# A change to a kernel

A Trainium2 kernel in raw Bass. Each change is traced through the code before it is run; then its result is given, and at the end why.

## The inputs

The reference program's inputs, by name, type and shape:

~~~text
x: float32 [8, 128, 512]
itok_B_2_6: int32 [8]
L0_cond_W_gate: float32 [1376, 512]
L0_cond_W_up: float32 [1376, 512]
L0_cond_W_down: float32 [512, 1376]
L0_cond_A_gate: float32 [1, 16, 16, 512]
L0_cond_B_gate: float32 [1, 16, 1376, 16]
L0_cond_A_up: float32 [1, 16, 16, 512]
L0_cond_B_up: float32 [1, 16, 1376, 16]
L0_cond_A_down: float32 [1, 16, 16, 1376]
L0_cond_B_down: float32 [1, 16, 512, 16]
L0_ffn_weight_q: int32 [512, 512]
L0_ffn_scale: float32 [512, 4]
L0_ffn_zero_point: float32 [512, 4]
L0_ffn_bias: float32 [512]
~~~

## The kernel

This version passes the check below. Parts that the changes do not touch are left out, as marked.

~~~python
from contextlib import ExitStack
import concourse.bass as bass
from concourse import mybir
F32 = mybir.dt.float32
F32R = mybir.dt.float32r
I32 = mybir.dt.int32
ALU = mybir.AluOpType
ACT = mybir.ActivationFunctionType
P = 128
Q = 32
NB, T, H, F, R = 8, 128, 512, 1376, 16
NT = NB * T
HALF = NT // 2
KT = H // P
FB = F // Q
FT = -(-FB // 4)
FQ = FT * Q
F3 = 3 * FQ
LAST = F - F3
NL = LAST // Q
KL = 3 * Q
# ... lines 22 to 28 stand in the diff
    gu_a = (a_gate, a_up)
    gu_b = (b_gate, b_up)
    x_flat = x.rearrange("b t h -> (b t) h")
    out_flat = out.rearrange("b t h -> (b t) h")
    idx_row = idx.rearrange("(a b) -> a b", a=1)
    with ExitStack() as ctx:
        size = 212736
        arena = ctx.enter_context(nc.sbuf_tensor("arena", [P, size // 4], F32))
        base = nc.sbuf_base - size
        base = (base + 31) // 32 * 32
# ... lines 39 to 44 left out
        def at(name, place, shape, dt=F32, plus=0):
            return nc.alloc_sbuf_tensor_at(name, shape, dt, offset=places[place] + plus)
# ... lines 47 to 61 left out
        xt_hi = at("xt_hi", "tokens", [P, KT, NT], F32R)
        xt_lo = at("xt_lo", "tokens", [P, KT, NT], F32R, KT * NT * 4)
        dt_hi = at("dt_hi", "tokens", [P, KT, NT], F32R)
        dt_lo = at("dt_lo", "tokens", [P, KT, NT], F32R, KT * NT * 4)
# ... lines 66 to 81 stand in the diff
        w_lo = at("w_lo", "wring", [P, 2, 2, KT, P], F32R, 2 * 2 * KT * P * 4)
        silu = at("silu", "temps", [P, 2, HALF])
        actf = at("actf", "temps", [P, 2, HALF], F32, 2 * HALF * 4)
        b_tr = at("b_tr", "by", [P, 2, 4 * FQ])
        b_hi = at("b_hi", "bhl", [P, 2, P], F32R)
        b_lo = at("b_lo", "bhl", [P, 2, P], F32R, 2 * P * 4)
        b_stack = at("b_stack", "sring", [P, 2, PAIRS, 2, P], F32R)
        ad_tr = at("ad_tr", "ady", [P, PAIRS, FT, Q])
        ad_parts = at("ad_parts", "adring", [P, 2, 2, 2, 2, Q], F32R)
        t_stack = at("t_stack", "tstack", [P, 2, NT], F32R)
        bd_tr = at("bd_tr", "tstack", [P, PAIRS, KT, P])
        bd_in = at("bd_in", "wd0", [P, PAIRS, 2, 4, KT * R])
        t_val = at("t_val", "wd0", [P, 2, PT], F32, 8192)
        t_hi = at("t_hi", "wd0", [P, 2, PT], F32R, 8192 + 2048)
        t_lo = at("t_lo", "wd0", [P, 2, PT], F32R, 8192 + 4096)
        mask = at("mask_t", "mask", [P, PT])
# ... lines 98 to 112 left out
        scale_t = at("scale_t", "sz", [P, 16])
        zero_t = at("zero_t", "sz", [P, 16], F32, 64)
        bias_t = at("bias_t", "bhl", [P, H])
        res = at("res", "wx", [P, 4, H])
        def bank(name):
            return ctx.enter_context(nc.psum_tensor(name, [P, HALF], F32))
        gate_ps = [bank(f"gate_ps{h}") for h in range(2)]
# ... lines 120 to 144 stand in the diff
        t_done, t_hied, t_loed = sem("t_done"), sem("t_hied"), sem("t_loed")
        bank_read = sem("bank_read")
        unit_done = sem("unit_done")
        silu_done, act_done, act_hied, act_loed = (sem(n) for n in ("silu_done", "act_done", "act_hied", "act_loed"))
        td_used = sem("td_used")
        td_done, td_copied, td_summed, td_masked, td_hied, td_loed = (
            sem(n) for n in ("td_done", "td_copied", "td_summed", "td_masked", "td_hied", "td_loed"))
        wd_tred, wd_hied, wd_loed = sem("wd_tred"), sem("wd_hied"), sem("wd_loed")
        down_done, down_hied = sem("down_done"), sem("down_hied")
        wq_zeroed, wq_scaled = sem("wq_zeroed"), sem("wq_scaled")
        wq_tred, wq_hied, wq_loed = sem("wq_tred"), sem("wq_hied"), sem("wq_loed")
# ... lines 156 to 239 stand in the diff
                    sp.wait_ge(wd_tred, t)
                for q in range(4):
                    n = FQ if q < 3 else LAST
                    sp.dma_start(wd_in[q * Q:(q + 1) * Q, :, 0:n],
                                 wd_rows[:, :, q * FQ:q * FQ + n]).then_inc(wd_landed, 16)
            load_wd(0)
            load_wd(1)
            sp.wait_ge(act_loed, 2 * FT)
# ... lines 248 to 253 stand in the diff
                    sp.wait_ge(out_stored[n % 4], 16 * (n // 4))
                sp.dma_start(res[:, n % 4, :], x_flat[n * P:(n + 1) * P, :]).then_inc(res_landed[n % 4], 16)
            for n in range(4):
# ... lines 257 to 259 left out
            for n in range(NB):
                sp.wait_ge(y_added, n + 1)
                sp.dma_start(out_flat[n * P:(n + 1) * P, :], res[:, n % 4, :]).then_inc(out_stored[n % 4], 16)
                if n + 4 < NB:
                    load_res(n + 4)
            for s in range(4):
# ... lines 266 to 318 stand in the diff
                last.then_inc(ad_hied, 1)
            def evacuate(j):
                for h in range(2):
                    act.wait_ge(unit_done, j * 2 + (h + 1))
                    nc.scalar.activation(silu[:, h, :], gate_ps[h][:, :], ACT.Silu).then_inc(silu_done, 1)
                    act.wait_ge(act_done, j * 2 + (h + 1))
                    nc.scalar.copy(act_hi[:, j, h * HALF:(h + 1) * HALF], actf[:, h, :]).then_inc(act_hied, 1)
            def evacuate_last():
                j = FT - 1
                for h in range(2):
                    act.wait_ge(unit_done, 2 * j + h + 1)
# ... lines 330 to 373 stand in the diff
                s = t % 2
                nc.scalar.copy(wl_hi[s][3 * Q:P, :, :], bd_tr[3 * Q:P, :, t, :])
# ... lines 376 to 385 stand in the diff
                    act.wait_ge(td_loed, 1)
                for p in range(2):
                    cols = slice(p * PT, (p + 1) * PT)
                    nc.scalar.copy(td_a[3 * Q:P, cols], td_ps[h][2 * p * Q:(2 * p + 1) * Q, cols])
                    last = nc.scalar.copy(td_b[3 * Q:P, cols], td_ps[h][(2 * p + 1) * Q:(2 * p + 2) * Q, cols])
# ... lines 391 to 400 left out
            for t in range(KT):
                act.wait_ge(wq_tred, t + 1)
                nc.scalar.copy(wq_hi[:, t, :], wq_tr[:, t % 2, :]).then_inc(wq_hied, 1)
            down_part(KT - 1)
# ... lines 405 to 429 stand in the diff
                    dve.wait_ge(w_hied, j * 2 + (g + 1))
# ... lines 431 to 445 stand in the diff
                                        ad_tr[0:rows, :, j, :].rearrange("p (h a) r -> p h a r", h=2),
                                        ad_parts[0:rows, slot, :, :, 0, :].bitcast(F32), SUB).then_inc(ad_loed, 1)
            def evacuate(j, rows=P):
                for h in range(2):
                    dve.wait_ge(silu_done, j * 2 + (h + 1))
                    nc.vector.tensor_tensor(actf[0:rows, h, :], up_ps[h][0:rows, :], silu[0:rows, h, :],
                                            ALU.mult).then_inc(act_done, 1)
                    dve.wait_ge(act_hied, j * 2 + (h + 1))
                    cols = slice(h * HALF, (h + 1) * HALF)
                    nc.vector.tensor_tensor(act_lo[0:rows, j, cols], actf[0:rows, h, :],
                                            act_hi[0:rows, j, cols].bitcast(F32), SUB).then_inc(act_loed, 1)
            def t_mask(h):
                dve.wait_ge(t_done, h + 1)
                for p in range(2):
                    rows = slice(2 * p * Q, 2 * (p + 1) * Q)
                    last = nc.vector.tensor_tensor(t_val[rows, h, :], t_ps[h][rows, p * PT:(p + 1) * PT],
                                                   mask[rows, :], ALU.mult)
                last.then_inc(bank_read, 1)
            def t_part(h):
# ... lines 465 to 526 stand in the diff
                if t:
                    dve.wait_ge(wd_loed, t)
                if t == 1:
# ... lines 530 to 538 left out
            def wd_part(t):
                s = t % 2
                dve.wait_ge(wd_hied, t + 1)
                nc.vector.tensor_tensor(wl_lo[s][KL:P, :, :], bd_tr[KL:P, :, t, :],
                                        wl_hi[s][KL:P, :, :].bitcast(F32), SUB)
                nc.vector.tensor_tensor(wl_lo[s][0:KL, :, :], wd_tr[0:KL, FT - 1:FT, :].broadcast_to([KL, PAIRS, P]),
# ... lines 545 to 554 stand in the diff
                dve.wait_ge(td_summed, h + 1)
                for p in range(2):
                    cols = slice(p * PT, (p + 1) * PT)
                    last = nc.vector.tensor_tensor(td_a[KL:P, cols], td_a[KL:P, cols], mask[KL:P, :], ALU.mult)
# ... lines 559 to 589 left out
            for n in range(NB):
                dve.wait_ge(y_done, n + 1)
                dve.wait_ge(biased, n + 1)
                nc.vector.tensor_tensor(res[:, n % 4, :], y_ps[n % 4][:, :], res[:, n % 4, :], ALU.add).then_inc(y_added, 1)
        @block.tensor
# ... lines 595 to 605 stand in the diff
                    for k in range(KT):
                        last = mm(t_ps[h][:, :], w[:, k, 2 * h:2 * h + 2, :, :], v[:, k, cols],
# ... lines 608 to 637 stand in the diff
                pe.wait_ge(ad_loed, j + 1)
                cols = slice(h * HALF, (h + 1) * HALF)
                w = ad_parts[0:rows, slot, h, :, :, :]
                mm(td_ps[h][:, :], w, act_hi[0:rows, j, cols], start=first, stop=False, skip_group_check=True)
                last = mm(td_ps[h][:, :], w, act_lo[0:rows, j, cols], start=False, stop=last_tile,
                          skip_group_check=True)
                if last_tile:
# ... lines 645 to 672 stand in the diff
            with pe.Fori(0, KT // 2) as i:
                for s in range(2):
# ... lines 675 to 723 left out
~~~

## The check

Each version is built for the chip and then run in the instruction-level simulator with its race detector on. The run must end, and the outputs must be finite and agree with the reference within bounds. A version can fail by a data race, a semaphore race, a deadlock, NaN or inf, wrong values, a read of memory that it has not written, or a refusal by the build. The simulator fills memory that was never written with NaN and refuses most reads of bytes that still belong to an earlier tile.

## Change 1, to the kernel above

~~~diff
--- before.py
+++ after.py
@@ -22,7 +22,7 @@
 PAIRS = NB // 2
 PT = 2 * T
 LORA_SCALE = 0.5
-PROLOGUE_TILES = 2
+PROLOGUE_TILES = 3
 def adaln_ffn(nc, x, idx, w_gate, w_up, w_down, a_gate, b_gate, a_up, b_up, a_down, b_down,
               wq, scale, zero_point, bias, out):
     gu_w = (w_gate, w_up)
@@ -66,16 +66,23 @@
         act_hi = at("act_hi", "act", [P, FT, NT], F32R)
         act_lo = at("act_lo", "act", [P, FT, NT], F32R, FT * NT * 4)
         early = 2 * NT * 4
-        x_in = at("x_in", "act", [P, NT // Q, P], F32, early)
-        x_tr = at("x_tr", "act", [P, KT, NT], F32, early + 16384)
-        a_in = at("a_in", "act", [P, 2, H], F32, early + 32768)
+        x_in = at("x_in", "act", [P, NB, H], F32, early)
+        a_in = at("a_in", "act", [P, 2, H], F32, early + 16384)
+        w_first = at("w_first", "act", [P, 2, H], F32, early + 20480)
+        ad_rows = at("ad_rows", "act", [P, F], F32, early + 24576)
+        ident = at("ident", "act", [P, P], F32, early + 30208)
+        idx_all = at("idx_all", "act", [P, NB], I32, early + 30720)
+        row_off = at("row_off", "act", [P, NB], F32, early + 30752)
+        own = at("own", "act", [P, NB], F32, early + 30784)
+        row_all = at("row_all", "act", [P, NB], F32, early + 30816)
+        row_own = at("row_own", "act", [P, NB], F32, early + 30848)
+        row_sum = at("row_sum", "act", [P, 1], F32, early + 30912)
+        row_id = at("row_id", "act", [P, 1], mybir.dt.uint32, early + 30880)
         low = FT * NT * 4 + early
         b_in = at("b_in", "act", [P, 2, 2, FB * R], F32, low)
         a_hi = at("a_hi", "act", [P, KT, PAIRS, 2, Q], F32R, low + 11264)
         a_lo = at("a_lo", "act", [P, KT, PAIRS, 2, Q], F32R, low + 11264 + 4096)
         ad_in = at("ad_in", "act", [P, PAIRS, FQ], F32, low + 11264 + 8192)
-        ident = at("ident", "act", [P, P], F32, low + 11264 + 8192 + 5632)
-        a_perm = at("a_perm", "act", [P, 2, KT, P], F32, low + 11264 + 8192 + 5632 + 512)
         w_in = at("w_in", "wx", [P, 2, 2, 4, P])
         w_tr = at("w_tr", "wy", [P, 2, KT, P])
         w_hi = at("w_hi", "wring", [P, 2, 2, KT, P], F32R)
@@ -120,25 +127,35 @@
         up_ps = [bank(f"up_ps{h}") for h in range(2)]
         td_ps = [bank(f"td_ps{h}") for h in range(2)]
         down_ps = [bank(f"down_ps{h}") for h in range(2)]
-        a_ps = td_ps
+        x_ps = [gate_ps + up_ps, [gate_ps[1], up_ps[1]] + td_ps]
+        w_ps = td_ps
+        a_ps = down_ps
         t_ps = down_ps
         y_ps = gate_ps + up_ps
         def sem(name):
             return ctx.enter_context(nc.semaphore(name))
         x_landed = [sem(f"x_landed{c}") for c in range(4)]
+        first_landed = [sem(f"first_landed{g}") for g in range(2)]
         w_landed = [sem(f"w_landed{s}") for s in range(2)]
-        a_landed, b_landed, ad_landed, bd_landed = (sem(n + "_landed") for n in ("a", "b", "ad", "bd"))
-        stack_landed = [sem(f"stack_landed{s}") for s in range(2)]
-        t_landed = [sem(f"t_landed{h}") for h in range(2)]
+        up_landed = [sem(f"up_landed{s}") for s in range(2)]
+        a_landed = [sem(f"a_landed{g}") for g in range(2)]
+        b_landed = [sem(f"b_landed{g}") for g in range(2)]
+        ad_landed, bd_landed = (sem(n + "_landed") for n in ("ad", "bd"))
+        idx_landed = sem("idx_landed")
+        rows_made = sem("rows_made")
         wd_landed, wq_landed, sz_landed, bias_landed = (sem(n) for n in ("wd_l", "wq_l", "sz_l", "bias_l"))
         res_landed = [sem(f"res_landed{s}") for s in range(4)]
         out_stored = [sem(f"out_stored{s}") for s in range(4)]
         consts = sem("consts")
+        ident_made = sem("ident_made")
         mask_made = sem("mask_made")
         x_tred, x_hied, x_loed = sem("x_tred"), sem("x_hied"), sem("x_loed")
-        a_permuted = sem("a_permuted")
+        first_tred = sem("first_tred")
+        stack_hied, stack_loed = sem("stack_hied"), sem("stack_loed")
+        ts_hied, ts_loed = sem("ts_hied"), sem("ts_loed")
         a_tred, a_hied, a_loed = sem("a_tred"), sem("a_hied"), sem("a_loed")
         w_tred, w_hied, w_loed = sem("w_tred"), sem("w_hied"), sem("w_loed")
+        ad_moved = sem("ad_moved")
         b_tred, b_hied, b_loed = sem("b_tred"), sem("b_hied"), sem("b_loed")
         ad_tred, ad_hied, ad_loed = sem("ad_tred"), sem("ad_hied"), sem("ad_loed")
         bd_tred = sem("bd_tred")
@@ -156,84 +173,67 @@
         biased = sem("biased")
         y_done, y_added = sem("y_done"), sem("y_added")
         block = ctx.enter_context(nc.Block())
-        W_DMAS = 2 * 4 * 2
-        W_LAST_DMAS = 2 * 4
-        STACK_DMAS = PAIRS * 3
-        T_DMAS = 2 * 2 * 3
+        W_LOAD = 4 * 2 * 16
+        W_LAST = 4 * 16
+        B_LOAD = NB * 2 * 16
         def peeled(j):
-            return j, j // 2 + 1, j % 2
+            return j, (j + 1) // 2, j % 2
         def in_loop(i, step):
-            return i * 2 + PROLOGUE_TILES + step, i + 2 + step // 2, step % 2
-        ROUNDS = (FT - 1 - PROLOGUE_TILES) // 2
+            first = PROLOGUE_TILES + step
+            return i * 2 + first, i + (first + 1) // 2, first % 2
+        ROUNDS = (FT - 2 - PROLOGUE_TILES) // 2
+        def load_w(eng, landed, g, j, slot, last=False):
+            three = gu_w[g][0:F3, :].rearrange("(a r j) (q c) -> q r a j c", a=3, r=Q, q=4)
+            four = gu_w[g][F3:F, :].rearrange("(r j) (q c) -> q r j c", r=Q, q=4)
+            for q in range(4):
+                rows = slice(q * Q, (q + 1) * Q)
+                eng.dma_start(w_in[rows, slot, g, 0:3, :], three[q, :, :, j, :]).then_inc(landed[slot], 16)
+                if not last:
+                    eng.dma_start(w_in[rows, slot, g, 3, :], four[q, :, j, :]).then_inc(landed[slot], 16)
+        def load_b(eng, g, ids):
+            for b in range(NB):
+                rows = slice(b // 2 * Q, (b // 2 + 1) * Q)
+                src = gu_b[g][0, ids[b]]
+                eng.dma_start(b_in[rows, g, b % 2, 0:3 * FT * R].rearrange("p (q c) -> p q c", q=3),
+                              src[0:F3, :].rearrange("(q r j) c -> r q (j c)", q=3, r=Q)).then_inc(b_landed[g], 16)
+                eng.dma_start(b_in[rows, g, b % 2, 3 * FT * R:FB * R],
+                              src[F3:F, :].rearrange("(r j) c -> r (j c)", r=Q)).then_inc(b_landed[g], 16)
         @block.sync
         def _(sp):
             def load_x(c):
-                rows = x_flat[c * PT:(c + 1) * PT, :].rearrange("(b r) (q c) -> q r b c", r=Q, q=4)
-                for q in range(4):
-                    sp.dma_start(x_in[q * Q:(q + 1) * Q, c * 8:(c + 1) * 8, :], rows[q]).then_inc(x_landed[c], 16)
-            def load_w(j, slot, last=False):
-                for g in range(2):
-                    three = gu_w[g][0:F3, :].rearrange("(a r j) (q c) -> q r a j c", a=3, r=Q, q=4)
-                    four = gu_w[g][F3:F, :].rearrange("(r j) (q c) -> q r j c", r=Q, q=4)
-                    for q in range(4):
-                        rows = slice(q * Q, (q + 1) * Q)
-                        sp.dma_start(w_in[rows, slot, g, 0:3, :], three[q, :, :, j, :]).then_inc(w_landed[slot], 16)
-                        if not last:
-                            sp.dma_start(w_in[rows, slot, g, 3, :], four[q, :, j, :]).then_inc(w_landed[slot], 16)
-            def move_stack(tile):
-                j, use, slot = tile
-                sp.wait_ge(b_loed, j + 1)
-                for p in range(PAIRS):
-                    for s, src in enumerate((b_hi, b_hi, b_lo)):
-                        sp.dma_start(b_stack[s * Q:(s + 1) * Q, slot, p, :, :].bitcast(F32),
-                                     src[p * Q:(p + 1) * Q, :, :].bitcast(F32)).then_inc(stack_landed[slot], 16)
-            def move_t(h):
-                sp.wait_ge(t_loed, h + 1)
-                for p in range(2):
-                    for g in range(2):
-                        for s, src in enumerate((t_hi, t_lo, t_hi)):
-                            rows = slice((2 * p + g) * Q, (2 * p + g + 1) * Q)
-                            cols = slice(h * HALF + p * PT, h * HALF + (p + 1) * PT)
-                            sp.dma_start(t_stack[s * Q:(s + 1) * Q, g, cols].bitcast(F32),
-                                         src[rows, h, :].bitcast(F32)).then_inc(t_landed[h], 16)
+                sp.dma_start(x_in[:, 2 * c:2 * c + 2, :], x[2 * c:2 * c + 2].rearrange("b t h -> t b h")
+                             ).then_inc(x_landed[c], 16)
+            def load_first(g):
+                sp.dma_start(w_first[0:KL, g, :], gu_w[g][0:F3, :].rearrange("(m j) h -> m j h", j=FT)[:, 0, :]
+                             ).then_inc(first_landed[g], 16)
+                sp.dma_start(w_first[KL:P, g, :], gu_w[g][F3:F, :].rearrange("(m j) h -> m j h", j=NL)[:, 0, :]
+                             ).then_inc(first_landed[g], 16)
             load_x(0)
-            load_w(0, 0)
+            load_first(0)
             load_x(1)
+            load_first(1)
             load_x(2)
             load_x(3)
-            load_w(1, 1)
             ids = [sp.value_load(idx_row[0:1, b:b + 1], min_val=0, max_val=R - 1) for b in range(NB)]
-            for b in range(NB):
-                rows = slice(b % 2 * R, b % 2 * R + R)
-                for q in range(4):
-                    n = FQ if q < 3 else LAST
-                    sp.dma_start(ad_in[q * Q + b % 2 * R:q * Q + b % 2 * R + R, b // 2, 0:n],
-                                 a_down[0, ids[b], :, q * FQ:q * FQ + n]).then_inc(ad_landed, 16)
-            move_t(0)
-            move_stack(peeled(0))
-            move_t(1)
-            for b in range(NB):
-                sp.dma_start(bd_in[3 * Q:P, b // 2, b % 2, :, :],
-                             b_down[0, ids[b]].rearrange("(q r t) c -> r q (t c)", q=4, r=Q)).then_inc(bd_landed, 16)
-            for q in range(4):
-                for src, dst in ((scale, scale_t), (zero_point, zero_t)):
-                    sp.dma_start(dst[q * Q:(q + 1) * Q, :], src.rearrange("(b r) g -> g r b", r=Q)[q],
-                                 allow_slow_non_contiguous=True).then_inc(sz_landed, 16)
-            def period(tile, after):
-                j, use, slot = tile
-                sp.wait_ge(w_tred, j * 2 + 2)
-                load_w(j + 2, slot)
-                move_stack(after)
-            for j in range(PROLOGUE_TILES):
-                period(peeled(j), peeled(j + 1))
+            load_b(sp, 0, ids)
+            load_w(sp, w_landed, 0, 1, 1)
+            load_w(sp, w_landed, 1, 1, 1)
+            load_w(sp, w_landed, 0, 2, 0)
+            load_w(sp, w_landed, 1, 2, 0)
+            def period(tile):
+                j, use, slot = tile
+                sp.wait_ge(w_tred, j * 2)
+                load_w(sp, w_landed, 0, j + 2, slot)
+            for j in range(1, PROLOGUE_TILES):
+                period(peeled(j))
             with sp.Fori(0, ROUNDS - 1) as i:
                 for step in range(2):
-                    period(in_loop(i, step), in_loop(i, step + 1))
-            period_j = FT - 3
-            sp.wait_ge(w_tred, 2 * period_j + 2)
-            load_w(FT - 1, period_j % 2, last=True)
-            move_stack(peeled(FT - 2))
-            move_stack(peeled(FT - 1))
+                    period(in_loop(i, step))
+            period(peeled(FT - 4))
+            sp.wait_ge(w_tred, 2 * (FT - 3))
+            load_w(sp, w_landed, 0, FT - 1, (FT - 1) % 2, last=True)
+            sp.wait_ge(b_loed, FT)
+            sp.wait_ge(stack_hied, FT)
             def load_wd(t):
                 wd_rows = w_down.rearrange("(q r t) f -> t r q f", q=4, r=Q)[t]
                 if t:
@@ -248,6 +248,7 @@
             for q in range(4):
                 sp.dma_start(wq_int[q * Q:(q + 1) * Q, :, :],
                              wq.rearrange("(b r) (q c) -> q r b c", r=Q, q=4)[q]).then_inc(wq_landed, 16)
+            sp.wait_ge(stack_loed, FT)
             sp.dma_start(bias_t[:, :], bias.rearrange("(a n) -> a n", a=1).broadcast_to([P, H])).then_inc(bias_landed, 16)
             def load_res(n):
                 if n >= 4:
@@ -266,53 +267,88 @@
                 sp.wait_ge(out_stored[s], 16 * (NB // 4))
         @block.gpsimd
         def _(pool):
+            pool.dma_start(idx_all[:, :], idx_row.broadcast_to([P, NB])).then_inc(idx_landed, 16)
             nc.gpsimd.memset(ident[:, :], 0.0).then_inc(consts, 1)
+            nc.gpsimd.memset(own[:, :], 1.0).then_inc(consts, 1)
             nc.gpsimd.memset(mask[0:Q, :], LORA_SCALE).then_inc(consts, 1)
-            pool.wait_ge(consts, 2)
+            pool.wait_ge(consts, 3)
             nc.gpsimd.affine_select(out=ident[:, :], in_=ident[:, :], compare_op=ALU.not_equal, fill=1.0, base=0,
-                                    pattern=[[-1, P]], channel_multiplier=1).then_inc(consts, 1)
+                                    pattern=[[-1, P]], channel_multiplier=1).then_inc(ident_made, 1)
+            nc.gpsimd.affine_select(out=own[:, :], in_=own[:, :], compare_op=ALU.is_ge, fill=0.0, base=0,
+                                    pattern=[[-R, NB]], channel_multiplier=1).then_inc(consts, 1)
+            pool.wait_ge(consts, 4)
+            nc.gpsimd.affine_select(out=own[:, :], in_=own[:, :], compare_op=ALU.is_ge, fill=0.0, base=R - 1,
+                                    pattern=[[R, NB]], channel_multiplier=-1).then_inc(consts, 1)
+            nc.gpsimd.iota(row_off[:, :], pattern=[[-R, NB]], base=0, channel_multiplier=1,
+                           allow_small_or_imprecise_dtypes=True).then_inc(consts, 1)
             nc.gpsimd.affine_select(out=mask[0:Q, 0:T], in_=mask[0:Q, 0:T], compare_op=ALU.is_ge, fill=0.0,
                                     base=R - 1, pattern=[[0, T]], channel_multiplier=-1).then_inc(consts, 1)
             nc.gpsimd.affine_select(out=mask[0:Q, T:PT], in_=mask[0:Q, T:PT], compare_op=ALU.is_ge, fill=0.0,
                                     base=-R, pattern=[[0, T]], channel_multiplier=1).then_inc(consts, 1)
+            ids = [pool.value_load(idx_row[0:1, b:b + 1], min_val=0, max_val=R - 1) for b in range(NB)]
+            pool.wait_ge(rows_made, 4)
+            for table, dst, landed in ((a_gate, a_in[:, 0, :], a_landed[0]), (a_up, a_in[:, 1, :], a_landed[1]),
+                                       (a_down, ad_rows[:, :], ad_landed)):
+                pool.indirect_dma_start(
+                    out=dst, out_offset=None, in_=table.rearrange("l a r n -> (l a r) n"),
+                    in_offset=bass.IndirectOffsetOnAxis(ap=row_id[:, 0:1], axis=0)).then_inc(landed, 16)
+            load_b(pool, 1, ids)
+            for b in range(NB):
+                pool.dma_start(bd_in[3 * Q:P, b // 2, b % 2, :, :],
+                               b_down[0, ids[b]].rearrange("(q r t) c -> r q (t c)", q=4, r=Q)).then_inc(bd_landed, 16)
+            def period(tile):
+                j, use, slot = tile
+                pool.wait_ge(w_tred, j * 2)
+                load_w(pool, up_landed, 1, j + 2, slot)
+            for j in range(1, PROLOGUE_TILES):
+                period(peeled(j))
+            with pool.Fori(0, ROUNDS - 1) as i:
+                for step in range(2):
+                    period(in_loop(i, step))
+            period(peeled(FT - 4))
+            pool.wait_ge(w_tred, 2 * (FT - 3))
+            load_w(pool, up_landed, 1, FT - 1, (FT - 1) % 2, last=True)
+            for q in range(4):
+                for src, dst in ((scale, scale_t), (zero_point, zero_t)):
+                    pool.dma_start(dst[q * Q:(q + 1) * Q, :], src.rearrange("(b r) g -> g r b", r=Q)[q],
+                                   allow_slow_non_contiguous=True).then_inc(sz_landed, 16)
             pool.wait_ge(bias_landed, 16)
             for n in range(NB):
                 pool.wait_ge(res_landed[n % 4], 16 * (n // 4 + 1))
                 nc.gpsimd.tensor_tensor(res[:, n % 4, :], res[:, n % 4, :], bias_t[:, :], ALU.add).then_inc(biased, 1)
         @block.scalar
         def _(act):
-            ids = [act.value_load(idx_row[0:1, b:b + 1], min_val=0, max_val=R - 1) for b in range(NB)]
-            for g in range(2):
-                for b in range(NB):
-                    act.dma_start(a_in[b * R:(b + 1) * R, g, :], gu_a[g][0, ids[b]]).then_inc(a_landed, 16)
-            for b in range(NB):
-                rows = slice(b // 2 * Q, (b // 2 + 1) * Q)
+            def x_part(h):
+                for k in range(KT):
+                    act.wait_ge(x_tred, KT * h + k + 1)
+                    nc.scalar.copy(xt_hi[:, k, h * HALF:(h + 1) * HALF], x_ps[h][k][:, :]).then_inc(x_hied, 1)
+            def w_part(tile, quads=4):
+                j, use, slot = tile
                 for g in range(2):
-                    src = gu_b[g][0, ids[b]]
-                    act.dma_start(b_in[rows, g, b % 2, 0:3 * FT * R].rearrange("p (q c) -> p q c", q=3),
-                                  src[0:F3, :].rearrange("(q r j) c -> r q (j c)", q=3, r=Q)).then_inc(b_landed, 16)
-                    act.dma_start(b_in[rows, g, b % 2, 3 * FT * R:FB * R],
-                                  src[F3:F, :].rearrange("(r j) c -> r (j c)", r=Q)).then_inc(b_landed, 16)
-            def x_part(c):
-                act.wait_ge(x_tred, c + 1)
-                cols = slice(c * PT, (c + 1) * PT)
-                nc.scalar.copy(xt_hi[:, :, cols], x_tr[:, :, cols]).then_inc(x_hied, 1)
-            def w_part(tile, quads=4):
-                j, use, slot = tile
-                for g in range(2):
-                    act.wait_ge(w_tred, j * 2 + (g + 1))
+                    act.wait_ge(w_tred, j * 2 + (g - 1))
                     nc.scalar.copy(w_hi[:, slot, g, :, 0:quads * Q], w_tr[:, g, :, 0:quads * Q]).then_inc(w_hied, 1)
-            def b_part(j, quads=4):
-                src = b_tr[:, :, :].rearrange("p g (q j r) -> p g q j r", q=4, j=FT) if quads == 4 else None
-                if quads == 4:
-                    src = src[:, :, :, j, :]
+            def b_part(tile, quads=4):
+                j, use, slot = tile
+                m = quads * Q
+                src = b_tr[:, :, 0:quads * FQ].rearrange("p g (q j r) -> p g q j r", q=quads, j=FT)[:, :, :, j, :]
+                def by_quad(ap):
+                    return ap.rearrange("p g (q r) -> p g q r", q=quads)
+                nc.scalar.copy(by_quad(b_hi[:, :, 0:m]), src).then_inc(b_hied, 1)
+                for p in range(PAIRS):
+                    for s in range(2):
+                        last = nc.scalar.copy(by_quad(b_stack[s * Q:(s + 1) * Q, slot, p, :, 0:m]),
+                                              src[p * Q:(p + 1) * Q])
+                last.then_inc(stack_hied, 1)
+            def t_part(h):
+                act.wait_ge(bank_read, h + 1)
+                nc.scalar.copy(t_hi[:, h, :], t_val[:, h, :]).then_inc(t_hied, 1)
+                for p in range(2):
                     for g in range(2):
-                        last = nc.scalar.copy(b_hi[:, g, :].rearrange("p (q r) -> p q r", q=4), src[:, g])
-                else:
-                    src = b_tr[:, :, 0:F3].rearrange("p g (q j r) -> p g q j r", q=3, j=FT)[:, :, :, j, :]
-                    for g in range(2):
-                        last = nc.scalar.copy(b_hi[:, g, 0:KL].rearrange("p (q r) -> p q r", q=3), src[:, g])
-                last.then_inc(b_hied, 1)
+                        for s in (0, 2):
+                            last = nc.scalar.copy(
+                                t_stack[s * Q:(s + 1) * Q, g, h * HALF + p * PT:h * HALF + (p + 1) * PT],
+                                t_val[(2 * p + g) * Q:(2 * p + g + 1) * Q, h, :])
+                last.then_inc(ts_hied, 1)
             def ad_part(j, slot, rows=P):
                 last = nc.scalar.copy(ad_parts[0:rows, slot, :, :, 0, :],
                                       ad_tr[0:rows, :, j, :].rearrange("p (h a) r -> p h a r", h=2))
@@ -330,44 +366,38 @@
                     nc.scalar.activation(silu[0:KL, h, :], gate_ps[h][0:KL, :], ACT.Silu).then_inc(silu_done, 1)
                     act.wait_ge(act_done, 2 * j + h + 1)
                     nc.scalar.copy(act_hi[0:KL, j, h * HALF:(h + 1) * HALF], actf[0:KL, h, :]).then_inc(act_hied, 1)
-            act.wait_ge(a_landed, 2 * NB * 16)
+            x_part(0)
             for g in range(2):
-                nc.scalar.copy(a_perm[:, g, :, :].rearrange("p k (q r) -> p q k r", q=4),
-                               a_in[:, g, :].rearrange("p (q k r) -> p q k r", q=4, k=KT)).then_inc(a_permuted, 1)
-            x_part(0)
+                act.wait_ge(first_tred, g + 1)
+                nc.scalar.copy(w_hi[:, 0, g, :, :], w_ps[g][:, :].rearrange("p (k m) -> p k m", k=KT)
+                               ).then_inc(w_hied, 1)
             x_part(1)
-            w_part(peeled(0))
             for g in range(2):
                 act.wait_ge(a_tred, g + 1)
                 nc.scalar.copy(a_hi[:, :, :, g, :],
                                a_ps[g][:, :].rearrange("p (k a c) -> p k a c", k=KT, a=PAIRS)).then_inc(a_hied, 1)
-            act.wait_ge(bank_read, 1)
-            nc.scalar.copy(t_hi[:, 0, :], t_val[:, 0, :]).then_inc(t_hied, 1)
+            t_part(0)
+            t_part(1)
             act.wait_ge(b_tred, 2)
-            b_part(0)
-            x_part(2)
-            x_part(3)
-            act.wait_ge(bank_read, 2)
-            nc.scalar.copy(t_hi[:, 1, :], t_val[:, 1, :]).then_inc(t_hied, 1)
-            act.wait_ge(ad_tred, 1)
+            b_part(peeled(0))
             def period(tile, after, quads=4):
                 j, use, slot = tile
-                nj, nuse, nslot = after
-                if not isinstance(j, int) or j >= 2:
-                    act.wait_ge(td_used, j - 1)
-                ad_part(j, slot)
                 if not isinstance(j, int) or j >= 1:
                     act.wait_ge(unit_done, j * 2)
                 w_part(after, quads)
-                act.wait_ge(stack_landed[slot], use * (16 * STACK_DMAS))
-                b_part(nj, quads)
+                b_part(after, quads)
+                if not isinstance(j, int) or j >= 1:
+                    if isinstance(j, int) and j == 1:
+                        act.wait_ge(ad_tred, 1)
+                    if not isinstance(j, int) or j >= 3:
+                        act.wait_ge(td_used, j - 2)
+                    ad_part(j - 1, 1 - slot)
                 evacuate(j)
             for j in range(PROLOGUE_TILES):
                 period(peeled(j), peeled(j + 1))
-            with act.Fori(0, ROUNDS - 1) as i:
+            with act.Fori(0, ROUNDS) as i:
                 for step in range(2):
                     period(in_loop(i, step), in_loop(i, step + 1))
-            period(peeled(FT - 3), peeled(FT - 2))
             period(peeled(FT - 2), peeled(FT - 1), 3)
             def wd_part(t):
                 act.wait_ge(wd_tred, t + 1)
@@ -376,10 +406,12 @@
                 nc.scalar.copy(wl_hi[s][0:KL, :, :],
                                wd_tr[0:KL, FT - 1:FT, :].broadcast_to([KL, PAIRS, P]))
                 nc.scalar.copy(wd_hi[s][:, :, :], wd_tr[:, 0:FT - 1, :]).then_inc(wd_hied, 1)
+            act.wait_ge(td_used, FT - 3)
+            ad_part(FT - 2, (FT - 2) % 2)
+            wd_part(0)
+            evacuate_last()
             act.wait_ge(td_used, FT - 2)
             ad_part(FT - 1, (FT - 1) % 2, KL)
-            wd_part(0)
-            evacuate_last()
             for h in range(2):
                 act.wait_ge(td_done, h + 1)
                 if h:
@@ -405,25 +437,26 @@
         @block.vector
         def _(dve):
             SUB = ALU.subtract
-            def x_transpose(c):
-                dve.wait_ge(x_landed[c], 4 * 16)
+            def x_part(h):
                 for k in range(KT):
-                    last = nc.vector.transpose(x_tr[:, k, c * PT:(c + 1) * PT].rearrange("p (b r) -> p b r", r=Q),
-                                               x_in[:, c * 8:(c + 1) * 8, k * Q:(k + 1) * Q])
-                last.then_inc(x_tred, 1)
-            def x_part(c):
-                dve.wait_ge(x_hied, c + 1)
-                cols = slice(c * PT, (c + 1) * PT)
-                nc.vector.tensor_tensor(xt_lo[:, :, cols], x_tr[:, :, cols], xt_hi[:, :, cols].bitcast(F32),
-                                        SUB).then_inc(x_loed, 1)
+                    dve.wait_ge(x_hied, KT * h + k + 1)
+                    cols = slice(h * HALF, (h + 1) * HALF)
+                    nc.vector.tensor_tensor(xt_lo[:, k, cols], x_ps[h][k][:, :], xt_hi[:, k, cols].bitcast(F32),
+                                            SUB).then_inc(x_loed, 1)
             def w_transpose(tile, quads=4):
                 j, use, slot = tile
-                dve.wait_ge(w_landed[slot], use * (16 * W_DMAS) if quads == 4
-                            else (use - 1) * 16 * W_DMAS + 16 * W_LAST_DMAS)
+                if isinstance(j, int) and j < 3:
+                    dve.wait_ge(w_landed[slot], 2 * W_LOAD)
+                elif quads == 4:
+                    dve.wait_ge(w_landed[slot], (use + 1) * W_LOAD)
+                    dve.wait_ge(up_landed[slot], (use - 1) * W_LOAD)
+                else:
+                    dve.wait_ge(w_landed[slot], use * W_LOAD + W_LAST)
+                    dve.wait_ge(up_landed[slot], (use - 2) * W_LOAD + W_LAST)
                 for g in range(2):
                     nc.vector.transpose(
                         w_tr[:, g, :, 0:quads * Q].rearrange("p k (a r) -> p a k r", r=Q),
-                        w_in[:, slot, g, 0:quads, :].rearrange("p a (k r) -> p a k r", r=Q)).then_inc(w_tred, 1)
+                        w_in[:, slot, g, 0:quads, :].rearrange("p a (r k) -> p a k r", k=KT)).then_inc(w_tred, 1)
             def w_part(tile, quads=4):
                 j, use, slot = tile
                 for g in range(2):
@@ -431,15 +464,20 @@
                     m = quads * Q
                     nc.vector.tensor_tensor(w_lo[:, slot, g, :, 0:m], w_tr[:, g, :, 0:m],
                                             w_hi[:, slot, g, :, 0:m].bitcast(F32), SUB).then_inc(w_loed, 1)
-            def b_part(j, quads=4):
+            def b_part(tile, quads=4):
+                j, use, slot = tile
                 dve.wait_ge(b_hied, j + 1)
                 m = quads * Q
-                for g in range(2):
-                    src = b_tr[:, g, 0:quads * FQ].rearrange("p (q j r) -> p q j r", q=quads, j=FT)[:, :, j, :]
-                    last = nc.vector.tensor_tensor(b_lo[:, g, 0:m].rearrange("p (q r) -> p q r", q=quads), src,
-                                                   b_hi[:, g, 0:m].rearrange("p (q r) -> p q r", q=quads).bitcast(F32),
-                                                   SUB)
-                last.then_inc(b_loed, 1)
+                src = b_tr[:, :, 0:quads * FQ].rearrange("p g (q j r) -> p g q j r", q=quads, j=FT)[:, :, :, j, :]
+                def by_quad(ap):
+                    return ap.rearrange("p g (q r) -> p g q r", q=quads)
+                nc.vector.tensor_tensor(by_quad(b_lo[:, :, 0:m]), src, by_quad(b_hi[:, :, 0:m]).bitcast(F32),
+                                        SUB).then_inc(b_loed, 1)
+                dve.wait_ge(b_loed, j + 1)
+                for p in range(PAIRS):
+                    last = nc.vector.tensor_copy(b_stack[2 * Q:3 * Q, slot, p, :, 0:m],
+                                                 b_lo[p * Q:(p + 1) * Q, :, 0:m].bitcast(F32))
+                last.then_inc(stack_loed, 1)
             def ad_part(j, slot, rows=P):
                 dve.wait_ge(ad_hied, j + 1)
                 nc.vector.tensor_tensor(ad_parts[0:rows, slot, :, :, 1, :],
@@ -465,62 +503,80 @@
                 dve.wait_ge(t_hied, h + 1)
                 nc.vector.tensor_tensor(t_lo[:, h, :], t_val[:, h, :], t_hi[:, h, :].bitcast(F32),
                                         SUB).then_inc(t_loed, 1)
-            x_transpose(0)
-            w_transpose(peeled(0))
-            x_transpose(1)
+                dve.wait_ge(t_loed, h + 1)
+                for p in range(2):
+                    for g in range(2):
+                        last = nc.vector.tensor_copy(
+                            t_stack[Q:2 * Q, g, h * HALF + p * PT:h * HALF + (p + 1) * PT],
+                            t_lo[(2 * p + g) * Q:(2 * p + g + 1) * Q, h, :].bitcast(F32))
+                last.then_inc(ts_loed, 1)
+            dve.wait_ge(consts, 8)
+            dve.wait_ge(idx_landed, 16)
+            nc.vector.scalar_tensor_tensor(out=row_all[:, :], in0=idx_all[:, :], scalar=float(R), in1=row_off[:, :],
+                                           op0=ALU.mult, op1=ALU.add).then_inc(rows_made, 1)
+            dve.wait_ge(rows_made, 1)
+            nc.vector.tensor_tensor(row_own[:, :], row_all[:, :], own[:, :], ALU.mult).then_inc(rows_made, 1)
+            dve.wait_ge(rows_made, 2)
+            nc.vector.reduce_sum(row_sum[:, 0:1], row_own[:, :], axis=mybir.AxisListType.X).then_inc(rows_made, 1)
+            dve.wait_ge(rows_made, 3)
+            nc.vector.tensor_copy(row_id[:, 0:1], row_sum[:, 0:1]).then_inc(rows_made, 1)
+            for q in range(1, 4):
+                last = nc.vector.tensor_copy(mask[q * Q:(q + 1) * Q, :], mask[0:Q, :])
+            last.then_inc(mask_made, 1)
             x_part(0)
-            w_part(peeled(0))
+            for g in range(2):
+                dve.wait_ge(w_hied, g + 1)
+                nc.vector.tensor_tensor(w_lo[:, 0, g, :, :], w_ps[g][:, :].rearrange("p (k m) -> p k m", k=KT),
+                                        w_hi[:, 0, g, :, :].bitcast(F32), SUB).then_inc(w_loed, 1)
             x_part(1)
             for g in range(2):
                 dve.wait_ge(a_hied, g + 1)
                 nc.vector.tensor_tensor(a_lo[:, :, :, g, :],
                                         a_ps[g][:, :].rearrange("p (k a c) -> p k a c", k=KT, a=PAIRS),
                                         a_hi[:, :, :, g, :].bitcast(F32), SUB).then_inc(a_loed, 1)
-            dve.wait_ge(consts, 5)
-            for q in range(1, 4):
-                last = nc.vector.tensor_copy(mask[q * Q:(q + 1) * Q, :], mask[0:Q, :])
-            last.then_inc(mask_made, 1)
             dve.wait_ge(mask_made, 1)
-            dve.wait_ge(b_landed, NB * 2 * 2 * 16)
+            for h in range(2):
+                t_mask(h)
+                t_part(h)
             for g in range(2):
+                dve.wait_ge(b_landed[g], B_LOAD)
                 nc.vector.transpose(b_tr[:, g, 0:F].rearrange("p (b r) -> p b r", r=Q),
                                     b_in[:, g, :, :].rearrange("p e (b c) -> p b e c", c=R)).then_inc(b_tred, 1)
-            t_mask(0)
-            t_part(0)
-            b_part(0)
-            for c in (2, 3):
-                x_transpose(c)
-            for c in (2, 3):
-                x_part(c)
-            t_mask(1)
-            t_part(1)
-            dve.wait_ge(ad_landed, NB * 4 * 16)
+            b_part(peeled(0))
+            def period(tile, after, quads=4):
+                j, use, slot = tile
+                w_transpose(after, quads)
+                w_part(after, quads)
+                b_part(after, quads)
+                if not isinstance(j, int) or j >= 1:
+                    ad_part(j - 1, 1 - slot)
+                evacuate(j)
+            period(peeled(0), peeled(1))
+            dve.wait_ge(ad_landed, 16)
+            for q in range(4):
+                n = FQ if q < 3 else LAST
+                for p in range(PAIRS):
+                    last = nc.vector.tensor_copy(ad_in[q * Q:(q + 1) * Q, p, 0:n],
+                                                 ad_rows[p * Q:(p + 1) * Q, q * FQ:q * FQ + n])
+            last.then_inc(ad_moved, 1)
+            dve.wait_ge(ad_moved, 1)
             for a in range(PAIRS):
                 nc.vector.transpose(ad_tr[0:KL, a, :, :], ad_in[0:KL, a, :].rearrange("p (r j) -> p j r", j=FT))
                 last = nc.vector.transpose(ad_tr[KL:P, a, 0:NL, :],
                                            ad_in[KL:P, a, 0:LAST].rearrange("p (r j) -> p j r", j=NL))
             last.then_inc(ad_tred, 1)
-            def period(tile, after, quads=4):
-                j, use, slot = tile
-                ad_part(j, slot)
-                w_transpose(after, quads)
-                w_part(after, quads)
-                b_part(after[0], quads)
-                evacuate(j)
-            period(peeled(0), peeled(1))
+            period(peeled(1), peeled(2))
+            period(peeled(2), peeled(3))
             dve.wait_ge(bd_landed, NB * 16)
-            dve.wait_ge(t_landed[1], 16 * T_DMAS)
             for a in range(PAIRS):
                 for t in range(KT):
                     last = nc.vector.transpose(
                         bd_tr[KL:P, a, t, :].rearrange("p (q r) -> p q r", q=4),
                         bd_in[KL:P, a, :, :, t * R:(t + 1) * R].rearrange("p e q c -> p q e c"))
             last.then_inc(bd_tred, 1)
-            period(peeled(1), peeled(2))
-            with dve.Fori(0, ROUNDS - 1) as i:
+            with dve.Fori(0, ROUNDS) as i:
                 for step in range(2):
                     period(in_loop(i, step), in_loop(i, step + 1))
-            period(peeled(FT - 3), peeled(FT - 2))
             period(peeled(FT - 2), peeled(FT - 1), 3)
             def wd_transpose(t):
                 dve.wait_ge(wd_landed, (t + 1) * 4 * 16)
@@ -545,10 +601,11 @@
                                         wl_hi[s][0:KL, :, :].bitcast(F32), SUB)
                 nc.vector.tensor_tensor(wd_lo[s][:, :, :], wd_tr[:, 0:FT - 1, :], wd_hi[s][:, :, :].bitcast(F32),
                                         SUB).then_inc(wd_loed, 1)
-            ad_part(FT - 1, (FT - 1) % 2, KL)
+            ad_part(FT - 2, (FT - 2) % 2)
             wd_transpose(0)
             wd_part(0)
             evacuate(FT - 1, KL)
+            ad_part(FT - 1, (FT - 1) % 2, KL)
             for h in range(2):
                 dve.wait_ge(td_copied, h + 1)
                 nc.vector.tensor_tensor(td_a[KL:P, :], td_a[KL:P, :], td_b[KL:P, :], ALU.add).then_inc(td_summed, 1)
@@ -595,11 +652,8 @@
         def _(pe):
             mm = nc.tensor.matmul
             def project_t(h):
-                pe.wait_ge(x_hied, 2 * h + 2)
-                pe.wait_ge(x_loed, 2 * h + 2)
-                if h == 0:
-                    pe.wait_ge(a_hied, 2)
-                    pe.wait_ge(a_loed, 2)
+                pe.wait_ge(x_loed, KT * (h + 1))
+                pe.wait_ge(a_loed, 2)
                 cols = slice(h * HALF, (h + 1) * HALF)
                 n = 0
                 for w, v in ((a_hi, xt_hi), (a_hi, xt_lo), (a_lo, xt_hi)):
@@ -608,30 +662,35 @@
                                   start=n == 0, stop=n == 3 * KT - 1)
                         n += 1
                 last.then_inc(t_done, 1)
-            def gate_up(tile, h, m=P):
-                j, use, slot = tile
-                if not isinstance(j, int) or j > 0:
+            products = [(w, v, k) for w, v in ((w_hi, xt_hi), (w_hi, xt_lo), (w_lo, xt_hi)) for k in range(KT)]
+            def weights(tile, h, m=P):
+                j, use, slot = tile
+                first = isinstance(j, int) and j == 0
+                if first:
+                    pe.wait_ge(x_loed, KT * (h + 1))
+                else:
                     pe.wait_ge(act_done, j * 2 + (h - 1))
-                else:
-                    pe.wait_ge(a_loed, 2)
-                cols = slice(h * HALF, (h + 1) * HALF)
-                banks = (gate_ps[h], up_ps[h])
-                products = [(w, v, k) for w, v in ((w_hi, xt_hi), (w_hi, xt_lo), (w_lo, xt_hi)) for k in range(KT)]
-                for g in range(2):
+                for g, ps in enumerate((gate_ps[h], up_ps[h])):
                     pe.wait_ge(w_hied, j * 2 + (g + 1))
                     for n, (w, v, k) in enumerate(products[:-1]):
                         if n == 2 * KT:
                             pe.wait_ge(w_loed, j * 2 + (g + 1))
-                        mm(banks[g][0:m, :], w[:, slot, g, k, 0:m], v[:, k, cols], start=n == 0, stop=False)
-                pe.wait_ge(stack_landed[slot], use * (16 * STACK_DMAS))
-                pe.wait_ge(t_landed[h], 16 * T_DMAS)
+                        mm(ps[0:m, :], w[:, slot, g, k, 0:m], v[:, k, h * HALF:(h + 1) * HALF],
+                           start=n == 0, stop=False)
+            def adapters(tile, h, m=P):
+                j, use, slot = tile
+                pe.wait_ge(stack_hied, j + 1)
+                pe.wait_ge(stack_loed, j + 1)
+                pe.wait_ge(ts_hied, h + 1)
+                pe.wait_ge(ts_loed, h + 1)
                 w, v, k = products[-1]
-                for g in range(2):
+                for g, ps in enumerate((gate_ps[h], up_ps[h])):
                     for p in range(2):
                         toks = slice(h * HALF + p * PT, h * HALF + (p + 1) * PT)
-                        mm(banks[g][0:m, p * PT:(p + 1) * PT], b_stack[0:KL, slot, 2 * h + p, g, 0:m],
+                        mm(ps[0:m, p * PT:(p + 1) * PT], b_stack[0:KL, slot, 2 * h + p, g, 0:m],
                            t_stack[0:KL, g, toks], start=False, stop=False, skip_group_check=True)
-                    last = mm(banks[g][0:m, :], w[:, slot, g, k, 0:m], v[:, k, cols], start=False, stop=True)
+                    last = mm(ps[0:m, :], w[:, slot, g, k, 0:m], v[:, k, h * HALF:(h + 1) * HALF],
+                              start=False, stop=True)
                 last.then_inc(unit_done, 1)
             def project_act(j, slot, h, rows=P, first=False, last_tile=False):
                 pe.wait_ge(act_loed, j * 2 + (h + 1))
@@ -645,28 +704,60 @@
                     last.then_inc(td_done, 1)
                 elif h == 1:
                     last.then_inc(td_used, 1)
-            pe.wait_ge(consts, 3)
+            def transpose(ps, c, rows):
+                return nc.tensor.transpose(ps[:, c * P:(c + 1) * P], rows, ident[:, :])
+            def tile_of(ap, k):
+                return ap.rearrange("p (m k) -> p k m", k=KT)[:, k]
+            def transpose_x(h):
+                for k in range(KT):
+                    for b in range(NB // 2):
+                        if k == 0 and b % 2 == 0:
+                            pe.wait_ge(x_landed[2 * h + b // 2], 16)
+                        last = transpose(x_ps[h][k], b, tile_of(x_in[:, h * NB // 2 + b, :], k))
+                    last.then_inc(x_tred, 1)
+            pe.wait_ge(ident_made, 1)
+            transpose_x(0)
             for g in range(2):
-                pe.wait_ge(a_permuted, g + 1)
+                pe.wait_ge(first_landed[g], 2 * 16)
                 for k in range(KT):
-                    last = nc.tensor.transpose(
-                        a_ps[g][:, k * P:(k + 1) * P],
-                        a_perm[:, g, k, :], ident[:, :])
+                    last = transpose(w_ps[g], k, tile_of(w_first[:, g, :], k))
+                last.then_inc(first_tred, 1)
+            pe.wait_ge(w_loed, 2)
+            transpose_x(1)
+            weights(peeled(0), 0)
+            for g in range(2):
+                pe.wait_ge(a_landed[g], 16)
+                for k in range(KT):
+                    last = transpose(a_ps[g], k, tile_of(a_in[:, g, :], k))
                 last.then_inc(a_tred, 1)
+            weights(peeled(0), 1)
             for h in range(2):
                 project_t(h)
-                gate_up(peeled(0), h)
-            for h in range(2):
-                gate_up(peeled(1), h)
+            for h in range(2):
+                adapters(peeled(0), h)
+            for h in range(2):
+                weights(peeled(1), h)
+                adapters(peeled(1), h)
+            for h in range(2):
+                weights(peeled(2), h)
+                adapters(peeled(2), h)
                 project_act(0, 0, h, first=True)
             with pe.Fori(0, ROUNDS) as i:
                 for step in range(2):
                     tile = in_loop(i, step)
                     for h in range(2):
-                        gate_up(tile, h)
-                        project_act(i * 2 + (PROLOGUE_TILES + step - 1), (step + 1) % 2, h)
-            for h in range(2):
-                gate_up(peeled(FT - 1), h, KL)
+                        weights(tile, h)
+                        adapters(tile, h)
+                        project_act(i * 2 + (PROLOGUE_TILES + step - 2), tile[2], h)
+            for h in range(2):
+                weights(peeled(FT - 2), h)
+                adapters(peeled(FT - 2), h)
+                project_act(FT - 4, FT % 2, h)
+            for h in range(2):
+                weights(peeled(FT - 1), h, KL)
+                adapters(peeled(FT - 1), h, KL)
+                project_act(FT - 3, (FT - 3) % 2, h)
+            for h in range(2):
                 project_act(FT - 2, (FT - 2) % 2, h)
             for h in range(2):
                 project_act(FT - 1, (FT - 1) % 2, h, rows=KL, last_tile=True)
~~~

### Trace

1. Hunks in diff order.
 - `PROLOGUE_TILES` goes from 2 to 3.
 - The early buffers in `act` are laid out anew: `x_in`, `a_in`, `w_first`, `ad_rows`, `ident` and the index tiles.
 - Banks: `x_ps`, `w_ps = td_ps`, `a_ps = down_ps`. Semaphores: `up_landed`, `first_landed`, `stack_hied/loed`, `ts_hied/loed`, `rows_made`, `ident_made`, `ad_moved`.
 - SP and Pool now share the weight loads. Pool gathers `a_in` and `ad_rows` by `row_id`, and loads half of `b_in`, `bd_in` and the scales.
 - ACT and DVE fill `b_stack` and `t_stack` in place of DMAs.
 - PE transposes x and weight tile 0. `gate_up` splits into `weights` and `adapters`. `project_act` lags by two tiles.

2. Constants: F=1376, FT=11, FQ=352, LAST=320, NL=10, KL=96, KT=4, ROUNDS=(11-2-3)//2=3. One tile of `act_hi` is 4096 bytes, so early=8192 is tile 2. `x_in` takes early+0..16384, `a_in` ..20480, `w_first` ..24576, `ad_rows` ..30080, `ident` 30208..30720, then five 32-byte tiles up to 30880, `row_id` at 30880 and `row_sum` at 30912..30916. The end, 39108, is below 45056, where `act_lo` starts. Nothing overlaps.

3. Do evacuations overwrite live early data? `act_hi` tile 2 (over `x_in`) is written after unit_done of tile 2, long after the PE transposes. `ad_rows` (tiles 8, 9) is read by DVE before period(1). `b_in` lies from `act_lo` tile 2 and is transposed before DVE's b_part(0). `a_hi` (tile 4 on) is read by `project_t`, which precedes unit_done on PE. All are ordered.

4. Index chain. Three memsets bring `consts` to 3; the first `own` select makes 4, and Pool waits for 4 before the second. That select, the iota and two mask selects make 8, which DVE awaits. Each wait needs every increment that can have been issued, so none is ambiguous. `own[p,b]` is 1 for 16b<=p<=16b+15; `row_all` is 16*idx[b]+p-16b; the sum leaves idx[b]*16+r, the row of "(l a r) n". Waits on `rows_made` 1, 2, 3 separate the dependent DVE operations, and Pool waits for 4. The values are small integers, exact in fp32.

5. Does the contraction order still match? `tile_of` uses "(m k)", so h=4m+k for x, a and `w_first`. `w_transpose` now reads "p a (r k)" in quadrant q: h=128q+4r+k=4(32q+r)+k, the same m. `w_first` takes rows m*11 of F3 and m*10 of the rest, which is j=0 of the "(a r j)" and "(r j)" views. Token columns are h*512+b*128+t. The values agree.

6. PSUM in the prologue. `transpose_x(0)` writes gate0, gate1, up0, up1; `w_first` goes to td0, td1. `transpose_x(1)` writes gate1, up1, td0, td1 after `pe.wait_ge(w_loed, 2)`. DVE reaches those increments after x_part(0), and each DVE read waits for ACT's `x_hied` or `w_hied`, so both readers are done. `weights(peeled(0), h)` waits x_loed 4, then 8. The a transposes use down0/1, and `project_t` waits `a_loed` 2. ACT and DVE read one bank in turn through the `hied` waits. The Trainium skill says different engines on one bank and quadrant collide; these waits keep them apart. Stale has_written bits are cleared by `start=n == 0`, and in the td banks by `start=first`.

7. Could the prologue deadlock? PE runs x0, first, x1, weights(0,0), a, weights(0,1), t, adapters. ACT and DVE run x0, first, x1, a, t, b in the same order. The first act_done wait is in weights(1,0), value 1, supplied by evacuate(0), which needs only adapters(0,0) and `w_part(1)`, `b_part(1)`. There is no cycle.

8. Weight load counts. One g adds 8*16=128. Tiles 1 and 2 both load through SP: 256 each, and the wait is 2*128. Tile 3 (use 2, slot 1): w_landed 384=(2+1)*128, up_landed 128=(2-1)*128. Tile 10 (use 5, slot 0): tiles 2,4,6,8 give 256+384=640, plus 64 is 704=5*128+64; up is 384+64=448=3*128+64. Exact. SP and Pool wait `w_tred` 2j before loading j+2: tile 1 ends at 2, tile 8 at 16=2*(FT-3). Loads run peeled 1,2, loop 3..6, then 7, then tile 10. `in_loop(i,1+1)` gives 2i+5, use i+3, slot 1, matching.

9. The removed `stack_landed` wait protected `b_hi` and `b_lo`. Can ACT overwrite `b_hi` for j+1 while DVE still reads j? ACT's w_part(j+1) first waits `w_tred` 2j+1, raised by a DVE transpose that follows DVE b_part(j). Closed. `b_lo` has only DVE users, with `dve.wait_ge(b_loed, j + 1)` before the copies; its rewrite for j+1 comes after DVE's `w_hied` wait, which ACT raises only after that same `w_tred` wait, so the copies of j are done. `b_stack` and `w_hi` slots: ACT waits unit_done 2j, so tile j-1 is finished; DVE follows through b_hied and w_hied. The stack order hi, hi, lo against hi, lo, hi is kept.

10. `t_stack`: ACT writes rows 0..31 and 64..95 from `t_val` after bank_read; DVE writes 32..63 after its own t_loed. `adapters` waits for both. `bd_tr` shares bytes but only partitions 96..127, so the dropped `t_landed` wait is unneeded.

11. `ad_parts`: ACT period(j) fills tile j-1, slot (j-1)%2, after td_used>=j-2 from j=3, so tile j-3 is consumed. For j=3 that is project_act(0), issued by PE with tile 2 and already reachable once unit_done 6 holds. In the loop PE uses i*2+1+step with `tile[2]`, tile j-2 with equal parity. Then 7 (slot 1), 8, 9, 10. The tail waits are td_used 8 for tile 9 and 9 for tile 10; project_act(7) and (8) are queued before anything needing those parts.

12. `ad_in` comes from `ad_rows[p*Q..]`: row 32p+16(b%2)+r goes to quadrant q, the old placement. `ad_moved` separates the copies from the transposes. These are single-input copies between 32-partition starts. The new `b_part` operands have three free dimensions, as `ad_part` has; PSUM is touched only by PE, ACT and DVE.

13. Tail overlays. SP waits b_loed 11 and stack_hied 11 before `wd_in`, and stack_loed 11 before `bias_t`, which shares `bhl`. `wd0` holds `t_val` and `bd_in`, both long consumed. `ad_part(FT-1)` now follows wd_part(0); where `wd_tr` lies is left out, so an overlap with `ady` cannot be established from the printed lines.

14. No fault is found. The riskiest access is the single-buffered `b_hi` rewrite, closed by `act.wait_ge(w_tred, j * 2 + (g - 1))`. The remaining doubt is the unseen placement of `wd_tr`. The forecast is a pass.

Verdict before the run: it passes the check (chance of passing: 84 in 100).

### Result

The version passed the check.

## Why change 1 passed

A near version was refused by the build:

~~~text
ValueError: Not accumulating in float32! This might be a precision bug. Fix or silence `with nc.allow_low_precision(reason=...):`
  line 801, in kernel: adaln_ffn(nc, *args, out)
  line 434, in adaln_ffn: @block.vector
  line 511, in _: nc.vector.reduce_sum(row_id[:, 0:1], row_own[:, :], axis=mybir.AxisListType.X).then_inc(rows_made, 1)
~~~

From that version to this one (the hunks that bear on the fault; 12 others are left out):

~~~diff
--- before.py
+++ after.py
@@ -77,4 +77,5 @@
         row_all = at("row_all", "act", [P, NB], F32, early + 30816)
         row_own = at("row_own", "act", [P, NB], F32, early + 30848)
+        row_sum = at("row_sum", "act", [P, 1], F32, early + 30912)
         row_id = at("row_id", "act", [P, 1], mybir.dt.uint32, early + 30880)
         low = FT * NT * 4 + early
@@ -283,5 +287,5 @@
                                     base=-R, pattern=[[0, T]], channel_multiplier=1).then_inc(consts, 1)
             ids = [pool.value_load(idx_row[0:1, b:b + 1], min_val=0, max_val=R - 1) for b in range(NB)]
-            pool.wait_ge(rows_made, 3)
+            pool.wait_ge(rows_made, 4)
             for table, dst, landed in ((a_gate, a_in[:, 0, :], a_landed[0]), (a_up, a_in[:, 1, :], a_landed[1]),
                                        (a_down, ad_rows[:, :], ad_landed)):
@@ -509,5 +518,7 @@
             nc.vector.tensor_tensor(row_own[:, :], row_all[:, :], own[:, :], ALU.mult).then_inc(rows_made, 1)
             dve.wait_ge(rows_made, 2)
-            nc.vector.reduce_sum(row_id[:, 0:1], row_own[:, :], axis=mybir.AxisListType.X).then_inc(rows_made, 1)
+            nc.vector.reduce_sum(row_sum[:, 0:1], row_own[:, :], axis=mybir.AxisListType.X).then_inc(rows_made, 1)
+            dve.wait_ge(rows_made, 3)
+            nc.vector.tensor_copy(row_id[:, 0:1], row_sum[:, 0:1]).then_inc(rows_made, 1)
             for q in range(1, 4):
                 last = nc.vector.tensor_copy(mask[q * Q:(q + 1) * Q, :], mask[0:Q, :])
~~~

The easiest place to break was the index that drives the indirect loads. `reduce_sum` now writes `row_sum[:, 0:1]`, declared F32, and a separate `tensor_copy` casts it into `row_id`, declared `mybir.dt.uint32`.

The near version reduced straight into `row_id`. The builder stopped at that line with "Not accumulating in float32!". The rule, from the message, is that `reduce_sum` accumulates into float32 unless low precision is explicitly allowed.

The extra step keeps its order. `dve.wait_ge(rows_made, 3)` separates the reduction from the cast, and `pool.wait_ge(rows_made, 4)` holds the gathers until the cast has finished. Waiting for 3 would have let Pool read `row_id` too early (not run). The four bytes at `early + 30912` are clear of `row_id` at `early + 30880` and of `row_own`, which ends at `early + 30880`. Indices reach at most 15*16+15 = 255, so the cast loses nothing.

Twelve other hunks between the two versions are left out. The build stopped at the reduction, so no run shows how the rest of the near version would have behaved.

On a chip. No chip run of this version is shown, and a pass in the simulator leaves that open.

The trace in hindsight. The forecast was right. Step 4 decided the index chain: three waits on `rows_made`, Pool's wait for 4, and integers exact in fp32. It did not ask which dtype `reduce_sum` writes, the one point where the near version was refused, so that risk was closed without being named. Step 8's recounts hold: 384 and 128 for tile 3, 704 and 448 for tile 10.

Step 13 rested on left-out lines for the place of `wd_tr`. The pass settles that doubt for the simulator only. Step 14 chose the `b_hi` rewrite as riskiest; its closing line does hold.

To carry over. When a kernel starts computing gather indices with `reduce_sum`, check that its output tile is float32 and the cast to an integer is a separate instruction, unless low precision is explicitly allowed. Then check that the consumer's wait counts that extra instruction.
